# A change to a kernel

A Trainium2 kernel in raw Bass. Each change is traced through the code before it is run; then its result is given, and at the end why.

## The inputs

From the reference program:

~~~python
kernel_name = 'mk_early_fusion_d2_tok_img256_r4_790b95'
~~~

The reference program's inputs, by name, type and shape:

~~~text
x: float32 [4, 1, 1024, 64]
txt: float32 [4, 77, 64]
L0_tok_d_gamma_batched: float32 [1024, 1024]
L0_tok_Wq: float32 [64, 64]
L0_tok_bq: float32 [64]
L0_tok_Wk: float32 [64, 64]
L0_tok_bk: float32 [64]
L0_tok_Wv: float32 [64, 64]
L0_tok_bv: float32 [64]
L0_tok_Wo: float32 [64, 64]
L0_tok_bo: float32 [64]
L0_tok_prelu_a: float32 []
L0_attn_Wf: float32 [64, 512]
L0_attn_Uf: float32 [128, 512]
L0_attn_bf: float32 [512]
L0_attn_Wb: float32 [64, 512]
L0_attn_Ub: float32 [128, 512]
L0_attn_bb: float32 [512]
L0_attn_Wd: float32 [256, 512]
L0_attn_Ud: float32 [128, 512]
L0_attn_bd: float32 [512]
L0_attn_Wo: float32 [128, 64]
L0_attn_bo: float32 [64]
L0_ffn_Wr: float32 [64, 64]
L0_ffn_br: float32 [64]
L0_ffn_W1: float32 [64, 64, 128]
L0_ffn_b1: float32 [64, 128]
L0_ffn_W2: float32 [64, 128, 64]
L0_ffn_b2: float32 [64, 64]
L1_attn_W: float32 [64, 64]
L1_attn_a: float32 [128, 1]
L1_ffn_attention_mask: float32 [8, 1, 1, 1024]
L1_ffn_wr: float32 [64, 1]
L1_ffn_br: float32 [1]
L1_ffn_w1: float32 [64, 256]
L1_ffn_b1: float32 [256]
L1_ffn_w2: float32 [256, 64]
L1_ffn_b2: float32 [64]
~~~

## The kernel

This version passes the check below. Parts that the changes do not touch are left out, as marked.

~~~python
from contextlib import ExitStack
import concourse.bass as bass
import concourse.mybir as mybir
F32 = mybir.dt.float32
BF16 = mybir.dt.bfloat16
F16 = mybir.dt.float16
U32 = mybir.dt.uint32
I32 = mybir.dt.int32
ACT = mybir.ActivationFunctionType
ALU = mybir.AluOpType
AX = mybir.AxisListType
P = 128
B = 4
T_IMG = 1024
T_TXT = 77
T = T_IMG + T_TXT
D = 64
T_TILES = -(-T // P)
T_PAD = T_TILES * P
IMG_TILES = T_IMG // P
# ... lines 21 to 23 left out
BANK = 512
EPS = 1e-5
H = 128
GATES = 4
GROUP = 4
# ... lines 29 to 31 left out
FRONT = BODY
# ... lines 33 to 38 left out
        self.eng, self.sem, self.n = eng, sem, 0
# ... lines 40 to 43 left out
def setup_constants(nc, sb, c):
# ... lines 45 to 49 left out
    with nc.semaphore("zeroed") as zeroed, nc.semaphore("selected") as selected, nc.Block() as block:
        @block.gpsimd
        def _(pool):
            pool.memset(c["ident"][:, :], 0.0).then_inc(zeroed, 1)
            pool.memset(c["ident_bf"][:, :], 0.0).then_inc(zeroed, 1)
            pool.memset(c["R"][:, :, :, :], 0.0)
            pool.memset(c["ones_row"][:, :], 1.0)
            pool.wait_ge(zeroed, 2)
            for m in (c["ident"], c["ident_bf"]):
                pool.affine_select(out=m[:, :], in_=m[:, :], compare_op=ALU.not_equal, fill=1.0,
                                   base=0, pattern=[[-1, P]], channel_multiplier=1).then_inc(selected, 1)
def token_mixer(nc, a, c):
    ctx = ExitStack()
    with ctx:
        def sb(name, shape, dt=F32):
            return ctx.enter_context(nc.sbuf_tensor(name, shape, dt))
        def sem(name):
            return ctx.enter_context(nc.semaphore(name))
        HALVES = T_IMG // BANK
        R, ident, ones_row = c["R"], c["ident"], c["ones_row"]
        gamma = sb("gamma", [P, IMG_TILES, T_IMG])
        gammaT = sb("gammaT", [P, IMG_TILES, T_IMG])
        x = sb("x_rows", [P, B, IMG_TILES, D])
        xT = sb("x_cols", [D, 2, T_IMG])
        qT = sb("qT", [D, 2, T_IMG])
        kT = sb("kT", [D, 2, T_IMG])
# ... lines 76 to 78 left out
        y = sb("y_rows", [P, IMG_TILES * D])
        neg = sb("y_neg", [P, IMG_TILES * D])
        w = {n: sb("tok_" + n, [D, D]) for n in ("Wq", "Wk", "Wv", "Wo")}
        bq, bk = sb("tok_bq", [D, 1]), sb("tok_bk", [D, 1])
        bv, bo = sb("tok_bv", [P, D]), sb("tok_bo", [P, D])
        slope = sb("tok_slope", [P, 1])
        ps_a = ctx.enter_context(nc.psum_tensor("tok_a", [P, HALVES, BANK], F32))
        ps_b = ctx.enter_context(nc.psum_tensor("tok_b", [P, HALVES, BANK], F32))
        ps_ret = ctx.enter_context(nc.psum_tensor("tok_ret", [D, HALVES, BANK], F32))
# ... lines 88 to 94 stand in the diff
        ret_filled, ret_emptied = sem("ret_filled"), sem("ret_emptied")
# ... lines 96 to 104 stand in the diff
            sp.dma_start(x[:, :, :, :].rearrange("p b k d -> p (b k) d"),
                         a["x"].rearrange("b o (k p) d -> p (b o k) d", p=P)).then_inc(loaded_x, 16)
            for n in w:
                sp.dma_start(w[n][:, :], a["L0_tok_" + n]).then_inc(loaded_w, 16)
            sp.dma_start(bq[:, :], a["L0_tok_bq"].rearrange("(d o) -> d o", o=1)).then_inc(loaded_w, 16)
            sp.dma_start(bk[:, :], a["L0_tok_bk"].rearrange("(d o) -> d o", o=1)).then_inc(loaded_w, 16)
            sp.dma_start(bv[:, :], a["L0_tok_bv"].partition_broadcast(P)).then_inc(loaded_w, 16)
# ... lines 112 to 148 stand in the diff
                                             start=True, stop=True)
                        return last
                    fill(turn(b, i), project)
                if b:
                    pe.wait_ge(v_emptied, b)
                for k in range(IMG_TILES):
# ... lines 155 to 166 stand in the diff
                    last.then_inc(applied, 1)
                    return last
                for s in range(IMG_TILES):
                    def scores(ps):
                        for h in range(HALVES):
# ... lines 172 to 178 stand in the diff
                pe.wait_ge(ret_emptied, b + 1)
                if b:
                    pe.wait_ge(y_done, b)
                for k in range(IMG_TILES):
                    last = pe.matmul(ps_y[:, k * D:(k + 1) * D], retT[:, k * P:(k + 1) * P], w["Wo"][:, :],
                                     start=True, stop=True, skip_group_check=True)
# ... lines 185 to 205 stand in the diff
        @block.vector
        def _(dve):
            chain = Link(dve, link)
            dve.wait_ge(loaded_w, 16 * 10)
            for b in range(B):
# ... lines 211 to 218 stand in the diff
                    dve.tensor_tensor(scaled[:, s % 2, :], pair[n % 2][:, :, :].rearrange("p h n -> p (h n)"),
                                      gammaT[:, s, :], ALU.mult).then_inc(emptied, 1)
                dve.wait_ge(y_filled, b + 1)
                chain(dve.tensor_tensor(y[:, :].rearrange("p (k d) -> p k d", d=D),
                                        ps_y[:, :].rearrange("p (k d) -> p k d", d=D),
                                        bo[:, None, :].to_broadcast([P, IMG_TILES, D]), ALU.add))
                chain(dve.tensor_scalar(neg[:, :], y[:, :], 0.0, slope[:, :], ALU.min, ALU.mult))
                dve.scalar_tensor_tensor(R[:, b, 0:IMG_TILES, :].rearrange("p k d -> p (k d)"), y[:, :], 0.0,
                                         neg[:, :], ALU.max, ALU.add).then_inc(y_done, 1)
                dve.wait_ge(y_done, b + 1)
def layer_norm(nc, c, tag):
    ctx = ExitStack()
    with ctx:
        def sb(name, shape, dt=F32):
            return ctx.enter_context(nc.sbuf_tensor(name + tag, shape, dt))
        def sem(name):
            return ctx.enter_context(nc.semaphore(name + tag))
        R, XN, XT, ident = c["R"], c["XN"], c["XT"], c["ident"]
        rows = R[:, :, :, :].rearrange("p b k d -> p (b k) d")
# ... lines 238 to 242 left out
        ps = [ctx.enter_context(nc.psum_tensor(f"ln{i}{tag}", [P, BANK], F32)) for i in range(2)]
        link, var_done, root_done = sem("ln_link"), sem("var_done"), sem("root_done")
        normed, turned, moved = sem("normed"), sem("turned"), sem("moved")
        block = ctx.enter_context(nc.Block())
# ... lines 247 to 278 left out
        def _(act):
            act.wait_ge(var_done, 1)
            act.activation(root[:, :], var[:, :], ACT.Sqrt).then_inc(root_done, 1)
            for n in range(TURNS):
                act.wait_ge(turned, n + 1)
                act.activation(XT[:, n * TURN * P:(n + 1) * TURN * P], ps[n % 2][:, :], ACT.Copy).then_inc(moved, 1)
            act.wait_ge(moved, TURNS)
def split_weight(dve, chain, parts, src, scratch, small=None):
# ... lines 287 to 295 left out
class Stream:
    def __init__(self, nc, ctx, tag, reverse):
        def sb(name, shape, dt=F32):
            return ctx.enter_context(nc.sbuf_tensor(name + tag, shape, dt))
        def sem(name):
            return ctx.enter_context(nc.semaphore(name + tag))
# ... lines 302 to 323 left out
    def slot(self, k):
# ... lines 325 to 402 left out
def lstm(nc, a, c):
    ctx = ExitStack()
    with ctx:
        def sb(name, shape, dt=F32, ctx=ctx):
            return ctx.enter_context(nc.sbuf_tensor(name, shape, dt))
        R, XT = c["R"], c["XT"]
        COLS = FRONT + T_PAD
# ... lines 410 to 415 left out
        with ExitStack() as fin:
            def sem(name):
                return fin.enter_context(nc.semaphore(name))
# ... lines 419 to 421 left out
            ps = [fin.enter_context(nc.psum_tensor(f"dec_out{i}", [P, BANK], F32)) for i in range(2)]
            loaded, scaled, filled, added, link = sem("lo"), sem("sc"), sem("fi"), sem("ad"), sem("li")
            block = fin.enter_context(nc.Block())
            rows = R[:, :, :, :].rearrange("p b k d -> p (b k) d")
            columns = hist[:, :, :].rearrange("p b t -> p (b t)")
            @block.sync
            def _(sp):
                sp.dma_start(w_out[:, :], a["L0_attn_Wo"]).then_inc(loaded, 16)
                sp.dma_start(b_out[:, :], a["L0_attn_bo"].partition_broadcast(P)).then_inc(loaded, 16)
            @block.tensor
            def _(pe):
                pe.wait_ge(scaled, 1)
                for n in range(TURNS):
                    if n >= 2:
                        pe.wait_ge(added, n - 1)
# ... lines 437 to 440 left out
                    last.then_inc(filled, 1)
            @block.vector
            def _(dve):
# ... lines 444 to 447 left out
                for n in range(TURNS):
                    m = min(TURN, N_TILES - n * TURN)
                    part = rows[:, n * TURN:n * TURN + m, :]
                    dve.wait_ge(filled, n + 1)
                    dve.tensor_tensor(part, part, ps[n % 2][:, 0:m * D].rearrange("p (k d) -> p k d", d=D), ALU.add)\
                       .then_inc(added, 1)
                dve.wait_ge(added, TURNS)
def encoder(nc, a, c, ctx, h_last, COLS):
    def sb(name, shape, dt=F32, ctx=ctx):
        return ctx.enter_context(nc.sbuf_tensor(name, shape, dt))
# ... lines 458 to 463 left out
    bias = [sb(f"bias{d}", [P, GATES * H], BF16) for d in range(2)]
    pick = sb("pick", [P, GROUP * B], BF16)
    with ExitStack() as prep:
# ... lines 467 to 471 left out
        loaded, link = (prep.enter_context(nc.semaphore(n)) for n in ("enc_loaded", "enc_link"))
        block = prep.enter_context(nc.Block())
        @block.sync
        def _(sp):
            for d, (wn, un, bn) in enumerate(names):
                sp.dma_start(u_raw[d][:, :], a[un]).then_inc(loaded, 16)
                for h in range(2):
                    sp.dma_start(w_raw[d][h * D:(h + 1) * D, :], a[wn]).then_inc(loaded, 16)
                sp.dma_start(b_raw[d][:, :], a[bn].partition_broadcast(P)).then_inc(loaded, 16)
        @block.vector
        def _(dve):
# ... lines 483 to 500 left out
            for d in range(2):
# ... lines 502 to 512 left out
                chain(dve.tensor_copy(bias[d][0:32, :], b_raw[d][0:32, :]))
                chain(dve.tensor_copy(bias[d][32:64, :], b_raw[d][32:64, :]))
                chain(dve.tensor_copy(bias[d][64:96, :], b_raw[d][64:96, :]))
                for q in (1, 2):
                    rows = slice(32 * q, 32 * q + 32)
                    for _ in range(q):
# ... lines 519 to 525 stand in the diff
            s = streams[d]
            base = FRONT + first_t if d == 0 else FRONT + T - GROUP - first_t
            out_ifg = s.z_ifg[group % 2][:, 0:GROUP * 3 * B].rearrange("p (t n) -> p t n", t=GROUP)
            out_o = s.z_o[group % 2][:, 0:GROUP * B].rearrange("p (t n) -> p t n", t=GROUP)
            moving = [x[:, :, bass.ds(base, GROUP)].rearrange("p b t -> p t b") for x in (x12, x31)]
            for g in gates:
                out = out_ifg[:, :, g * B:(g + 1) * B] if g < 3 else out_o
                for i, m in enumerate((moving[0], moving[0], moving[1])):
# ... lines 534 to 545 left out
    def _(act):
        act.wait_ge(streams[0].tanh_done, 1)
        act.activation(h_last[:, 0, :], streams[0].tanh_c[:, :], ACT.Tanh)
        def step(t, k, j):
            for s in streams:
                s.act_step(act, t, k)
        time_loop(act, step)
# ... lines 553 to 576 left out
def decoder(nc, a, c, ctx, h_last, hist):
    def sb(name, shape, dt=F32):
        return ctx.enter_context(nc.sbuf_tensor(name, shape, dt))
    def sem(name):
        return ctx.enter_context(nc.semaphore(name))
# ... lines 582 to 584 left out
    with ExitStack() as prep:
        def psb(name, shape, dt=F32):
            return prep.enter_context(nc.sbuf_tensor(name, shape, dt))
# ... lines 588 to 594 left out
        ps = prep.enter_context(nc.psum_tensor("z_ps", [P, BANK], F32))
        loaded, link, scaled, made = (prep.enter_context(nc.semaphore(n)) for n in ("d_ld", "d_lk", "d_sc", "d_mk"))
        block = prep.enter_context(nc.Block())
        @block.sync
        def _(sp):
            sp.dma_start(u_raw[:, :], a["L0_attn_Ud"]).then_inc(loaded, 16)
            sp.dma_start(w_raw[:, :, :], a["L0_attn_Wd"].rearrange("(k p) n -> p k n", p=H)).then_inc(loaded, 16)
            with nc.allow_non_contiguous_dma(reason="512 biases, once"):
                sp.dma_start(b_raw[:, :], a["L0_attn_bd"].rearrange("(g p) -> p g", p=H)).then_inc(loaded, 16)
        @block.tensor
        def _(pe):
            pe.wait_ge(scaled, 1)
            for g in range(GATES):
                for k in range(2):
                    last = pe.matmul(ps[:, g * B:(g + 1) * B], w_raw[:, k, g * H:(g + 1) * H], h_last[:, k, :],
                                     start=(k == 0), stop=(k == 1), skip_group_check=True)
            last.then_inc(made, 1)
        @block.vector
        def _(dve):
# ... lines 614 to 628 left out
            chain(dve.tensor_tensor(z_full[:, :].rearrange("p (g b) -> p g b", b=B),
                                    ps[:, 0:GATES * B].rearrange("p (g b) -> p g b", b=B),
                                    b_raw[:, :, None].to_broadcast([H, GATES, B]), ALU.add))
# ... lines 632 to 638 stand in the diff
    def _(pe):
        def seed(group, which=(0, 1)):
            out_ifg = s.z_ifg[group % 2][:, 0:GROUP * 3 * B].rearrange("p (t n) -> p t n", t=GROUP)
            out_o = s.z_o[group % 2][:, 0:GROUP * B].rearrange("p (t n) -> p t n", t=GROUP)
            both = ((out_ifg, slice(0, 3 * B)), (out_o, slice(3 * B, 4 * B)))
            for out, cols in [both[w] for w in which]:
                for i in range(3):
                    m = z[i][:, None, cols].to_broadcast([H, GROUP, cols.stop - cols.start])
# ... lines 647 to 654 left out
    def _(act):
        act.wait_ge(s.tanh_done, 1)
        act.activation(s.h_full[:, :], s.tanh_c[:, :], ACT.Tanh)
        time_loop(act, lambda t, k, j: s.act_step(act, t, k))
# ... lines 659 to 673 left out
    def _(pool):
        for half in range(2):
            pool.memset(hist[:, 2 * half:2 * half + 2, T:], 0.0).then_inc(kept, 1)
        def keep(j, group, n):
            first = j * BODY + group * GROUP
            pool.wait_ge(s.full_done, first + n + 1)
            pool.tensor_copy(hist[:, :, bass.ds(first, n)], recent[:, group % 2, :, 0:n]).then_inc(kept, 1)
# ... lines 681 to 685 left out
E = 64
HID = 128
PAIRS = 2 * B * T
EXPERT_TILES = (PAIRS + E * (P - 1)) // P
BATCH = 4
BATCHES = 2 * -(-EXPERT_TILES // (2 * BATCH))
SLOT_TILES = BATCHES * BATCH
SLOTS = SLOT_TILES * P
SCRATCH_TILES = SLOT_TILES + 1
LEVELS = -(-(B * T) // P)
def scratch_arrays(nc, c):
    c["slots"] = [nc.dram_tensor(f"slots{k}", (SCRATCH_TILES * P, D), F32).ap() for k in range(2)]
    c["answers"] = nc.dram_tensor("answers", (SCRATCH_TILES * P, D), F32).ap()
def clear_scratch(eng, c, zeros, cleared):
    n = 0
    width = zeros.shape[1]
    for m in c["slots"]:
        flat = m.rearrange("(p k) d -> p (k d)", p=P)
        for at in range(0, SCRATCH_TILES * D, width):
            w = min(width, SCRATCH_TILES * D - at)
            eng.dma_start(flat[:, at:at + w], zeros[:, 0:w]).then_inc(cleared, 16)
            n += 1
    eng.dma_start(c["answers"][SLOTS:, :], zeros[:, 0:D]).then_inc(cleared, 16)
    return n + 1
def experts(nc, a, c):
    ctx = ExitStack()
    with ctx:
        def sb(name, shape, dt=F32, ctx=ctx):
            return ctx.enter_context(nc.sbuf_tensor(name, shape, dt))
        slot = sb("slot", [P, 2, N_TILES], U32)
        gate = sb("gate", [P, 2, N_TILES])
# ... lines 717 to 726 stand in the diff
    with ctx:
        def sb(name, shape, dt=F32):
            return ctx.enter_context(nc.sbuf_tensor(name, shape, dt))
        def sem(name):
            return ctx.enter_context(nc.semaphore(name))
# ... lines 732 to 742 left out
        before = sb("before", [P, P], BF16)
# ... lines 744 to 759 left out
        ps = [ctx.enter_context(nc.psum_tensor(f"route{i}", [P, BANK], F32)) for i in range(2)]
        loaded, built, filled, read = sem("r_loaded"), sem("r_built"), sem("r_filled"), sem("r_read")
        masks, link, exp_in, exp_out, sent = sem("masks"), sem("r_link"), sem("exp_in"), sem("exp_out"), sem("sent")
        block = ctx.enter_context(nc.Block())
# ... lines 764 to 766 left out
        def _(sp):
            sp.dma_start(wr[:, :], a["L0_ffn_Wr"]).then_inc(loaded, 16)
            sp.dma_start(br[:, :], a["L0_ffn_br"].partition_broadcast(P)).then_inc(loaded, 16)
            sp.wait_ge(sent, 1)
            with nc.allow_non_contiguous_dma(reason="one number per slot tile, once"):
                sp.dma_start(owner[0:1, 0:P], own_i[:, 0:1]).then_inc(loaded, 16)
                sp.dma_start(owner[0:1, P:SLOT_TILES], own_i[0:SLOT_TILES - P, 1:2]).then_inc(loaded, 16)
            sp.wait_ge(loaded, 64)
# ... lines 775 to 787 left out
        def _(pe):
            pe.wait_ge(loaded, 32)
            for n in range(TURNS):
# ... lines 791 to 796 left out
                last.then_inc(filled, 1)
            pe.wait_ge(masks, 1)
            for m in range(2 * TURNS):
# ... lines 800 to 802 left out
                pe.matmul(ps[(TURNS + m) % 2][:, 0:rhs.shape[1]], (before if m % 2 else ones)[:, :], rhs,
                          start=True, stop=True).then_inc(filled, 1)
        @block.scalar
        def _(act):
            act.wait_ge(exp_in, 1)
            act.activation(g2, g2, ACT.Exp).then_inc(exp_out, 1)
        @block.vector
        def _(dve):
# ... lines 811 to 817 left out
            for n in range(TURNS):
                k = len(range(N_TILES)[tiles(n)])
                dve.wait_ge(filled, n + 1)
# ... lines 821 to 845 left out
            for m in range(2 * TURNS):
                n = m // 2
                k = len(range(N_TILES)[tiles(n)])
                dve.wait_ge(filled, TURNS + m + 1)
                dve.tensor_copy((place if m % 2 else total)[:, tiles(n), :],
                                ps[(TURNS + m) % 2][:, 0:k * E].rearrange("p (k e) -> p k e", e=E)).then_inc(read, 1)
# ... lines 852 to 879 left out
            for k in range(2):
                chain(dve.tensor_tensor(room[:, :, :], place[:, :, :], hot[k][:, :, :], ALU.mult))
                chain(dve.tensor_reduce(slot_f[:, k, :], room[:, :, :], AX.X, ALU.add))
# ... lines 883 to 889 stand in the diff
            return ctx.enter_context(nc.sbuf_tensor(name, shape, dt))
        def sem(name):
# ... lines 892 to 913 stand in the diff
                for k in range(2):
                    if i:
                        pool.wait_ge(done[k], 16 * i)
                    pool.indirect_dma_start(c["slots"][k], bass.IndirectOffsetOnAxis(ap=slot[:, k, i:i + 1], axis=0),
# ... lines 918 to 921 left out
        def _(pe):
            def turn(n):
                if n >= 2:
                    pe.wait_ge(moved, n - 1)
# ... lines 926 to 932 stand in the diff
                    turn(n + 1)
                pe.wait_ge(moved, n + 1)
                if n >= 2:
                    pe.wait_ge(added, n - 1)
                for j in range(BATCH):
                    last = pe.matmul(psO[n % 2][:, j * D:(j + 1) * D], mixT[:, n % 2, j * P:(j + 1) * P], b2[:, :],
                                     start=True, stop=True, skip_group_check=True)
                last.then_inc(filled, 1)
        @block.scalar
        def _(act):
            for n in range(TURNS):
                act.wait_ge(turned, n + 1)
                if n >= 2:
                    act.wait_ge(filled, n - 1)
                act.activation(mixT[:, n % 2, :], psT[n % 2][0:E, :], ACT.Copy).then_inc(moved, 1)
        @block.vector
        def _(dve):
            for n in range(TURNS):
                part = rows[:, n * BATCH:(n + 1) * BATCH, :]
                dve.wait_ge(filled, n + 1)
# ... lines 953 to 959 stand in the diff
            return ctx.enter_context(nc.sbuf_tensor(name, shape, dt))
# ... lines 961 to 966 stand in the diff
        w1_now = sb("w1_now", [D + 1, 2, BATCH, HID])
        hid = sb("hid", [HID, 2, BATCH * P])
        res = sb("res", [P, 2, BATCH, D])
# ... lines 970 to 972 left out
        loaded = [sem(f"x_loaded{i}") for i in range(2)]
        added = sem("x_added")
# ... lines 975 to 977 left out
        hid_filled = sem("x_hid")
# ... lines 979 to 983 left out
        dst = c["answers"][0:SLOTS, :].rearrange("(n k p) d -> p n k d", p=P, k=BATCH)
        block = ctx.enter_context(nc.Block())
        def early(n):
            return isinstance(n, int) and n < 2
        def pipeline(eng, *parts):
            def turn(m, h):
                for lag, step in parts:
                    shift, half = divmod(h - lag, 2)
                    n = 2 * (m + shift) + half
                    if not isinstance(n, int) or 0 <= n < BATCHES:
                        step(n, half, m + shift)
# ... lines 995 to 1003 left out
        def _(sp):
            def load(n, h, m):
                if not early(n):
                    sp.wait_ge(added, n)
                for k in range(2):
                    sp.dma_start(raw[k][:, h, :, :], src[k][:, bass.ds(n, 1), :, :][:, 0, :, :])\
                      .then_inc(loaded[h], 16)
            pipeline(sp, (0, load))
        @block.vector
        def _(dve):
            def add(n, h, m):
# ... lines 1015 to 1017 left out
                dve.tensor_tensor(rows[:, h, :, 0:D], raw[0][:, h, :, :], raw[1][:, h, :, :], ALU.add).then_inc(added, 1)
            def relu(n, h, m):
                dve.wait_ge(hid_filled, n + 1)
# ... lines 1021 to 1036 stand in the diff
                pe.wait_ge(added, n + 2)
                if not early(n):
                    pe.wait_ge(moved, n - 1)
                for j in range(BATCH):
                    last = pe.transpose(psX[h][:, j * P:(j + 1) * P], rows[:, h, j, :], ident[:, :])
                last.then_inc(turned, 1)
            def hidden(n, h, m):
# ... lines 1044 to 1048 left out
                last.then_inc(hid_filled, 1)
# ... lines 1050 to 1060 left out
        def _(act):
            def move(n, h, m):
                act.wait_ge(turned, n + 1)
                if not early(n):
                    act.wait_ge(hid_filled, n - 1)
                act.activation(cols[0:D, h, :], psX[h][0:D, :], ACT.Copy).then_inc(moved, 1)
# ... lines 1067 to 1078 left out
def gather_answers(nc, c, slot, gate):
    ctx = ExitStack()
    with ctx:
        rows = c["R"][:, :, :, :].rearrange("p b k d -> p (b k) d")
# ... lines 1083 to 1085 left out
        fetched = [ctx.enter_context(nc.semaphore(f"fetched{i}")) for i in range(CHUNKS)]
        link = ctx.enter_context(nc.semaphore("g_link"))
        block = ctx.enter_context(nc.Block())
        @block.gpsimd
        def _(pool):
            for i in range(N_TILES):
                for k in range(2):
                    pool.indirect_dma_start(got[:, k, i, :], None, c["answers"],
                                            bass.IndirectOffsetOnAxis(ap=slot[:, k, i:i + 1], axis=0))\
                        .then_inc(fetched[i // PER], 16)
# ... lines 1096 to 1108 left out
def graph_attention(nc, a, c):
    ctx = ExitStack()
    with ctx:
        def sb(name, shape, dt=F32):
            return ctx.enter_context(nc.sbuf_tensor(name, shape, dt))
        def sem(name):
            return ctx.enter_context(nc.semaphore(name))
        XT, ident = c["XT"], c["ident"]
        rows = c["R"][:, :, :, :].rearrange("p b k d -> p (b k) d")
# ... lines 1118 to 1127 left out
        tmp = sb("ga_tmp", [P, T])
# ... lines 1129 to 1137 left out
        wide = ctx.enter_context(nc.psum_tensor("ga_wide", [P, len(CH), BANK], F32))
        ps = [ctx.enter_context(nc.psum_tensor(f"ga_ps{i}", [P, BANK], F32)) for i in range(2)]
        loaded, link = sem("ga_loaded"), sem("ga_link")
        filled, read = sem("ga_filled"), sem("ga_read")
# ... lines 1142 to 1145 left out
        block = ctx.enter_context(nc.Block())
        HT = 7
        H_TURNS = -(-N_TILES // HT)
# ... lines 1149 to 1153 left out
        def _(sp):
            sp.dma_start(w[:, 0:D], a["L1_attn_W"]).then_inc(loaded, 16)
            for i in range(2):
                sp.dma_start(av[:, i:i + 1], a["L1_attn_a"][i * D:(i + 1) * D, :]).then_inc(loaded, 16)
        @block.tensor
        def _(pe):
            pe.wait_ge(loaded, 48)
            pe.transpose(ps[0][0:D, 0:D], w[:, 0:D], ident[0:D, 0:D]).then_inc(filled, 1)
# ... lines 1162 to 1183 left out
            turn = 2 + H_TURNS
# ... lines 1185 to 1230 left out
        def _(dve):
# ... lines 1232 to 1261 left out
            turn = 2 + H_TURNS
# ... lines 1263 to 1278 left out
            for b in range(B):
# ... lines 1280 to 1288 left out
                turn = finish(b, turn)
FFN = 4 * D
KEPT = int(0.5 * T) - 1
def depths(nc, a, c):
    ctx = ExitStack()
    with ctx:
        def sb(name, shape, dt=F32):
            return ctx.enter_context(nc.sbuf_tensor(name, shape, dt))
        def sem(name):
            return ctx.enter_context(nc.semaphore(name))
        XT, XN, ident = c["XT"], c["XN"], c["ident"]
        rows = c["R"][:, :, :, :].rearrange("p b k d -> p (b k) d")
        HALVES = FFN // P
        wr, br = sb("md_wr", [D, 1]), sb("md_br", [P, 1])
        wr_rep = sb("md_rep", [D, P])
        w1, b1 = sb("md_w1", [D, FFN]), sb("md_b1", [P, HALVES])
        w2, b2 = sb("md_w2", [P, HALVES, D]), sb("md_b2", [P, D])
# ... lines 1306 to 1318 left out
        ps = [ctx.enter_context(nc.psum_tensor(f"md_ps{i}", [P, BANK], F32)) for i in range(2)]
# ... lines 1320 to 1322 left out
        loaded, link, built = sem("md_loaded"), sem("md_link"), sem("md_built")
        rep_done, filled, read = sem("md_rep_s"), sem("md_filled"), sem("md_read")
        cols_done, cleared = sem("md_cols"), sem("md_cleared")
        h_filled, h_read, y_filled, y_read = sem("md_hf"), sem("md_hr"), sem("md_yf"), sem("md_yr")
        block = ctx.enter_context(nc.Block())
        @block.sync
        def _(sp):
            sp.dma_start(wr[:, :], a["L1_ffn_wr"]).then_inc(loaded, 16)
            sp.dma_start(br[:, :], a["L1_ffn_br"].partition_broadcast(P)).then_inc(loaded, 16)
            sp.dma_start(w1[:, :], a["L1_ffn_w1"]).then_inc(loaded, 16)
            sp.dma_start(w2[:, :, :], a["L1_ffn_w2"].rearrange("(k p) d -> p k d", p=P)).then_inc(loaded, 16)
            sp.dma_start(b2[:, :], a["L1_ffn_b2"].partition_broadcast(P)).then_inc(loaded, 16)
            with nc.allow_non_contiguous_dma(reason="256 biases, once"):
                sp.dma_start(b1[:, :], a["L1_ffn_b1"].rearrange("(k p) -> p k", p=P)).then_inc(loaded, 16)
        @block.gpsimd
        def _(pool):
            for m in (earlier, later):
                pool.memset(m[:, :], 1.0).then_inc(built, 1)
            pool.wait_ge(built, 2)
            for m, s in ((earlier, 1), (later, -1)):
                pool.affine_select(out=m[:, :], in_=m[:, :], compare_op=ALU.is_gt, fill=0.0, base=0,
                                   pattern=[[-s, P]], channel_multiplier=s).then_inc(built, 1)
        @block.tensor
        def _(pe):
            pe.wait_ge(rep_done, 1)
            for n, (s, e) in enumerate(CH):
                if n >= 2:
                    pe.wait_ge(read, n - 1)
                pe.matmul(ps[n % 2][:, 0:e - s], wr_rep[:, :], XT[0:D, s:e], start=True, stop=True).then_inc(filled, 1)
            pe.wait_ge(read, len(CH))
            flat = wide[:, :, :].rearrange("p b t -> p (b t)")
# ... lines 1354 to 1374 left out
        def _(act):
            act.wait_ge(loaded, 16 * 6)
            flat = wide[:, :, :].rearrange("p b t -> p (b t)")
            for n, (s, e) in enumerate(CH):
                act.wait_ge(filled, n + 1)
                act.activation(flat[:, s:e], ps[n % 2][:, 0:e - s], ACT.Identity, bias=br[:, :]).then_inc(read, 1)
# ... lines 1381 to 1387 left out
        def _(dve):
# ... lines 1389 to 1414 left out
            for n in range(Y_TURNS):
# ... lines 1416 to 1418 left out
                dve.tensor_tensor(y[:, sl, :], psY[n % 2][:, 0:m * D].rearrange("p (k d) -> p k d", d=D),
                                  b2[:, None, :].to_broadcast([P, m, D]), ALU.add).then_inc(y_read, 1)
# ... lines 1421 to 1423 left out
_INS = ['x', 'txt', 'L0_tok_d_gamma_batched', 'L0_tok_Wq', 'L0_tok_bq', 'L0_tok_Wk', 'L0_tok_bk', 'L0_tok_Wv',
        'L0_tok_bv', 'L0_tok_Wo', 'L0_tok_bo', 'L0_tok_prelu_a', 'L0_attn_Wf', 'L0_attn_Uf', 'L0_attn_bf',
        'L0_attn_Wb', 'L0_attn_Ub', 'L0_attn_bb', 'L0_attn_Wd', 'L0_attn_Ud', 'L0_attn_bd', 'L0_attn_Wo',
        'L0_attn_bo', 'L0_ffn_Wr', 'L0_ffn_br', 'L0_ffn_W1', 'L0_ffn_b1', 'L0_ffn_W2', 'L0_ffn_b2', 'L1_attn_W',
        'L1_attn_a', 'L1_ffn_wr', 'L1_ffn_br', 'L1_ffn_w1', 'L1_ffn_b1', 'L1_ffn_w2', 'L1_ffn_b2']
def program(nc, a, out, stages=99, start=None):
    with ExitStack() as ctx:
        def sb(name, shape, dt=F32):
            return ctx.enter_context(nc.sbuf_tensor(name, shape, dt))
        c = {}
# ... lines 1434 to 1459 stand in the diff
        @block.sync
        def _(sp):
            for b in range(B):
                sp.dma_start(c["R"][:, b, 0:IMG_TILES, :], src[b, 0:T_IMG, :].rearrange("(k p) d -> p k d", p=P)).then_inc(done, 16)
                sp.dma_start(c["R"][0:LAST_ROWS, b, T_TILES - 1, :], src[b, T_IMG:T, :]).then_inc(done, 16)
            sp.wait_ge(done, 16 * 2 * B)
def store(nc, c, out):
    with nc.semaphore("stored") as stored, nc.Block() as block:
        @block.sync
        def _(sp):
            for b in range(B):
                sp.dma_start(out[b, 0:T_IMG, :].rearrange("(k p) d -> p k d", p=P), c["R"][:, b, 0:IMG_TILES, :])\
                  .then_inc(stored, 16)
                sp.dma_start(out[b, T_IMG:T, :], c["R"][0:LAST_ROWS, b, T_TILES - 1, :]).then_inc(stored, 16)
            sp.wait_ge(stored, 16 * 2 * B)
# ... lines 1475 to 1490 left out
~~~

## The check

Each version is built for the chip and then run in the instruction-level simulator with its race detector on. The run must end, and the outputs must be finite and agree with the reference within bounds. A version can fail by a data race, a semaphore race, a deadlock, NaN or inf, wrong values, a read of memory that it has not written, or a refusal by the build. The simulator fills memory that was never written with NaN and refuses most reads of bytes that still belong to an earlier tile. The race detector takes semaphore waits and drains, with what follows from them, as order. Queue order serves between TensorE's matmuls and transposes, except in the row-tile case below; on another engine it does not order a compute instruction's write after an earlier compute instruction's read, whatever the distance. It also counts as data races, when nothing orders them, two engines on one PSUM bank and 32-partition quadrant, reads included; two matmuls from different row tiles of one tiling mode into one bank and quadrant; and two Pool instructions in which different Q7 cores both read or both write the same 16 partitions, the cores being counted from each operand's start partition. A wait on an engine's compute instruction covers its earlier compute instructions. Most reads of SBUF or PSUM bytes last written under another tensor's name are refused, padding included.

## Change 1, to the kernel above

~~~diff
--- before.py
+++ after.py
@@ -88,7 +88,8 @@
         ps_v = ctx.enter_context(nc.psum_tensor("tok_v", [P, BANK], F32))
         ps_y = ctx.enter_context(nc.psum_tensor("tok_y", [P, BANK], F32))
         pair = (ps_a, ps_b)
-        loaded_x, loaded_w, loaded_g = sem("loaded_x"), sem("loaded_w"), sem("loaded_g")
+        loaded_x, loaded_w = sem("loaded_x"), sem("loaded_w")
+        loaded_g = [sem(f"loaded_g{k}") for k in range(IMG_TILES)]
         filled = sem("filled")
         emptied = sem("emptied")
         v_filled, v_emptied = sem("v_filled"), sem("v_emptied")
@@ -96,9 +97,12 @@
         y_filled, y_done = sem("y_filled"), sem("y_done")
         applied = sem("applied")
         link = sem("tok_link")
-        PER_B = 3 + IMG_TILES
+        COLS, Q, K, SCORES = 0, 1, 2, 3
+        PER_B = SCORES + IMG_TILES
         def turn(b, i):
-            return IMG_TILES + b * PER_B + i
+            return i + b * PER_B + (IMG_TILES if b or i >= SCORES else 0)
+        def gamma_turn(k):
+            return SCORES + k
         block = ctx.enter_context(nc.Block())
         @block.sync
         def _(sp):
@@ -112,37 +116,32 @@
             sp.dma_start(bo[:, :], a["L0_tok_bo"].partition_broadcast(P)).then_inc(loaded_w, 16)
             sp.dma_start(slope[:, :], a["L0_tok_prelu_a"].partition_broadcast(P)).then_inc(loaded_w, 16)
             sp.dma_start(R[0:LAST_ROWS, :, T_TILES - 1, :], a["txt"].rearrange("b p d -> p b d")).then_inc(loaded_w, 16)
-            sp.wait_ge(loaded_w, 16 * 10)
-        @block.gpsimd
-        def _(pool):
             g = a["L0_tok_d_gamma_batched"].rearrange("(k p) s -> p k s", p=P)
             for k in range(IMG_TILES):
-                pool.dma_start(gamma[:, k, :], g[:, k, :]).then_inc(loaded_g, 16)
-            pool.wait_ge(loaded_g, 16 * IMG_TILES)
+                sp.dma_start(gamma[:, k, :], g[:, k, :]).then_inc(loaded_g[k], 16)
+            sp.wait_ge(loaded_w, 16 * 10)
         @block.tensor
         def _(pe):
             def fill(n, make):
                 if n >= 2:
                     pe.wait_ge(emptied, n - 1)
                 make(pair[n % 2]).then_inc(filled, 1)
-            pe.wait_ge(loaded_g, 16 * IMG_TILES)
-            for s in range(IMG_TILES):
+            def turn_gamma(k):
                 def gammas(ps):
-                    for k in range(IMG_TILES):
-                        last = pe.transpose(ps[:, k // 4, (k % 4) * P:(k % 4 + 1) * P],
+                    for s in range(IMG_TILES):
+                        last = pe.transpose(ps[:, s // 4, (s % 4) * P:(s % 4 + 1) * P],
                                             gamma[:, k, s * P:(s + 1) * P], ident[:, :])
                     return last
-                fill(s, gammas)
-            pe.wait_ge(loaded_x, 16)
-            pe.wait_ge(loaded_w, 16 * 10)
-            for b in range(B):
+                pe.wait_ge(loaded_g[k], 16)
+                fill(gamma_turn(k), gammas)
+            def project_tokens(b):
                 def columns(ps):
                     for k in range(IMG_TILES):
                         last = pe.transpose(ps[0:D, k // 4, (k % 4) * P:(k % 4 + 1) * P], x[:, b, k, :], ident[:, :])
                     return last
-                fill(turn(b, 0), columns)
-                pe.wait_ge(emptied, turn(b, 0) + 1)
-                for i, n in ((1, "Wq"), (2, "Wk")):
+                fill(turn(b, COLS), columns)
+                pe.wait_ge(emptied, turn(b, COLS) + 1)
+                for i, n in ((Q, "Wq"), (K, "Wk")):
                     def project(ps):
                         for h in range(HALVES):
                             last = pe.matmul(ps[0:D, h, :], w[n][:, :], xT[:, b % 2, h * BANK:(h + 1) * BANK],
@@ -155,12 +154,20 @@
                     last = pe.matmul(ps_v[:, k * D:(k + 1) * D], xT[:, b % 2, k * P:(k + 1) * P], w["Wv"][:, :],
                                      start=True, stop=True, skip_group_check=True)
                 last.then_inc(v_filled, 1)
-                pe.wait_ge(emptied, turn(b, 2) + 1)
+            pe.wait_ge(loaded_x, 16)
+            pe.wait_ge(loaded_w, 16 * 10)
+            project_tokens(0)
+            for k in range(IMG_TILES):
+                turn_gamma(k)
+            for b in range(B):
+                if b:
+                    project_tokens(b)
+                pe.wait_ge(emptied, turn(b, K) + 1)
                 pe.wait_ge(v_emptied, b + 1)
                 if b:
                     pe.wait_ge(ret_emptied, b)
                 def apply(s):
-                    pe.wait_ge(emptied, turn(b, 3 + s) + 1)
+                    pe.wait_ge(emptied, turn(b, SCORES + s) + 1)
                     for h in range(HALVES):
                         last = pe.matmul(ps_ret[:, h, :], v[:, b % 2, s, :], scaled[:, s % 2, h * BANK:(h + 1) * BANK],
                                          start=(s == 0), stop=(s == IMG_TILES - 1))
@@ -172,7 +179,7 @@
                             last = pe.matmul(ps[:, h, :], kT[:, b % 2, s * P:(s + 1) * P],
                                              qT[:, b % 2, h * BANK:(h + 1) * BANK], start=True, stop=True)
                         return last
-                    fill(turn(b, 3 + s), scores)
+                    fill(turn(b, SCORES + s), scores)
                     if s:
                         apply(s - 1)
                 apply(IMG_TILES - 1)
@@ -185,21 +192,25 @@
                 last.then_inc(y_filled, 1)
         @block.scalar
         def _(act):
-            for s in range(IMG_TILES):
-                act.wait_ge(filled, s + 1)
-                act.activation(gammaT[:, s, :], pair[s % 2][:, :, :].rearrange("p h n -> p (h n)"),
-                               ACT.Copy).then_inc(emptied, 1)
+            def flat(n, parts=P):
+                return pair[n % 2][0:parts, :, :].rearrange("p h n -> p (h n)")
+            act.wait_ge(loaded_w, 16 * 10)
             for b in range(B):
                 if b >= 2:
                     act.wait_ge(v_filled, b - 1)
-                act.wait_ge(filled, turn(b, 0) + 1)
-                act.activation(xT[:, b % 2, :], pair[turn(b, 0) % 2][0:D, :, :].rearrange("p h n -> p (h n)"),
-                               ACT.Copy).then_inc(emptied, 1)
-                act.wait_ge(loaded_w, 16 * 10)
-                for i, (dst, bias) in ((1, (qT, bq)), (2, (kT, bk))):
-                    act.wait_ge(filled, turn(b, i) + 1)
-                    act.activation(dst[:, b % 2, :], pair[turn(b, i) % 2][0:D, :, :].rearrange("p h n -> p (h n)"),
-                                   ACT.Identity, bias=bias[:, :]).then_inc(emptied, 1)
+                n = turn(b, COLS)
+                act.wait_ge(filled, n + 1)
+                act.activation(xT[:, b % 2, :], flat(n, D), ACT.Copy).then_inc(emptied, 1)
+                for i, (dst, bias) in ((Q, (qT, bq)), (K, (kT, bk))):
+                    n = turn(b, i)
+                    act.wait_ge(filled, n + 1)
+                    act.activation(dst[:, b % 2, :], flat(n, D), ACT.Identity, bias=bias[:, :]).then_inc(emptied, 1)
+                if b == 0:
+                    for k in range(IMG_TILES):
+                        n = gamma_turn(k)
+                        act.wait_ge(filled, n + 1)
+                        act.activation(gammaT[:, :, k * P:(k + 1) * P],
+                                       flat(n).rearrange("p (s t) -> p s t", t=P), ACT.Copy).then_inc(emptied, 1)
                 act.wait_ge(applied, IMG_TILES * (b + 1))
                 act.activation(retT[:, :], ps_ret[:, :, :].rearrange("p h n -> p (h n)"), ACT.Copy)\
                    .then_inc(ret_emptied, 1)
@@ -211,8 +222,10 @@
                 dve.wait_ge(v_filled, b + 1)
                 dve.tensor_tensor(v[:, b % 2, :, :], ps_v[:, :].rearrange("p (k d) -> p k d", d=D),
                                   bv[:, None, :].to_broadcast([P, IMG_TILES, D]), ALU.add).then_inc(v_emptied, 1)
+                if b == 0:
+                    dve.wait_ge(emptied, gamma_turn(IMG_TILES))
                 for s in range(IMG_TILES):
-                    n = turn(b, 3 + s)
+                    n = turn(b, SCORES + s)
                     dve.wait_ge(filled, n + 1)
                     if IMG_TILES * b + s >= 2:
                         dve.wait_ge(applied, IMG_TILES * b + s - 1)
@@ -519,7 +532,17 @@
                         chain(dve.tensor_tensor(b_raw[d][rows, :], b_raw[d][rows, :], bias[d][rows, :], ALU.subtract))
                         chain(dve.tensor_copy(bias[d][rows, :], b_raw[d][rows, :]))
     streams = [Stream(nc, ctx, "_fwd", False), Stream(nc, ctx, "_bwd", True)]
+    zeros = sb("zeros", [P, 2048])
+    zeroed, cleared = (ctx.enter_context(nc.semaphore(n)) for n in ("zeros_made", "cleared"))
     block = ctx.enter_context(nc.Block())
+    @block.gpsimd
+    def _(pool):
+        pool.memset(zeros[:, :], 0.0).then_inc(zeroed, 1)
+    @block.sync
+    def _(sp):
+        sp.wait_ge(zeroed, 1)
+        n = clear_scratch(sp, c, zeros, cleared)
+        sp.wait_ge(cleared, 16 * n)
     @block.tensor
     def _(pe):
         def seed(d, group, first_t, gates):
@@ -632,7 +655,16 @@
             split_weight(dve, chain, [t[:, :] for t in z], z_full[:, :], z_rest[:, :])
     s = Stream(nc, ctx, "_dec", False)
     kept = sem("kept")
+    expert_weights = sem("expert_weights")
     block = ctx.enter_context(nc.Block())
+    @block.sync
+    def _(sp):
+        sp.dma_start(c["w1"][0:D, :, :], a["L0_ffn_W1"].rearrange("e d h -> d e h")).then_inc(expert_weights, 16)
+        sp.dma_start(c["w1"][D:D + 1, :, :], a["L0_ffn_b1"].rearrange("(o e) h -> o e h", o=1))\
+          .then_inc(expert_weights, 16)
+        sp.dma_start(c["w2"][:, :, :], a["L0_ffn_W2"].rearrange("e h d -> h e d")).then_inc(expert_weights, 16)
+        sp.dma_start(c["b2"][:, :], a["L0_ffn_b2"]).then_inc(expert_weights, 16)
+        sp.wait_ge(expert_weights, 64)
     def full(t, k):
         return recent[:, k // GROUP % 2, :, k % GROUP]
     @block.tensor
@@ -717,10 +749,8 @@
         combine = sb("combine", [P, N_TILES, E])
         owner = sb("owner", [1, SLOT_TILES], I32)
         route(nc, a, c, slot, gate, combine, owner)
-        w1 = sb("w1_all", [D + 1, E, HID])
-        w2 = sb("w2_all", [HID, E, D])
-        scatter_rows(nc, a, c, slot, combine, w1, w2)
-        run_experts(nc, c, owner, w1, w2)
+        scatter_rows(nc, c, slot, combine)
+        run_experts(nc, c, owner)
         gather_answers(nc, c, slot, gate)
 def route(nc, a, c, slot, gate, combine, owner):
     ctx = ExitStack()
@@ -883,7 +913,7 @@
                 rim = slot_f[:, k, T_TILES - 1::T_TILES]
                 chain(dve.tensor_scalar(rim, rim, spare[:, :], None, ALU.add))
             chain(dve.tensor_copy(slot[:, :, :], slot_f[:, :, :]))
-def scatter_rows(nc, a, c, slot, combine, w1, w2):
+def scatter_rows(nc, c, slot, combine):
     ctx = ExitStack()
     with ctx:
         def sb(name, shape, dt=F32):
@@ -892,22 +922,14 @@
             return ctx.enter_context(nc.semaphore(name))
         rows = c["R"][:, :, :, :].rearrange("p b k d -> p (b k) d")
         XN, ident = c["XN"], c["ident"]
-        b2 = sb("b2_all", [E, D])
+        b2 = c["b2"]
         mixT = sb("mixT", [E, 2, BATCH * P])
         TURNS = N_TILES // BATCH
         psT = [ctx.enter_context(nc.psum_tensor(f"mixT{i}", [P, BANK], F32)) for i in range(2)]
         psO = [ctx.enter_context(nc.psum_tensor(f"mixO{i}", [P, BANK], F32)) for i in range(2)]
-        loaded, weights = sem("s_loaded"), sem("s_weights")
         turned, moved, filled, added = sem("s_turned"), sem("s_moved"), sem("s_filled"), sem("s_added")
         done = [sem(f"scattered{k}") for k in range(2)]
         block = ctx.enter_context(nc.Block())
-        @block.sync
-        def _(sp):
-            sp.dma_start(b2[:, :], a["L0_ffn_b2"]).then_inc(loaded, 16)
-            sp.dma_start(w1[0:D, :, :], a["L0_ffn_W1"].rearrange("e d h -> d e h")).then_inc(weights, 16)
-            sp.dma_start(w1[D:D + 1, :, :], a["L0_ffn_b1"].rearrange("(o e) h -> o e h", o=1)).then_inc(weights, 16)
-            sp.dma_start(w2[:, :, :], a["L0_ffn_W2"].rearrange("e h d -> h e d")).then_inc(weights, 16)
-            sp.wait_ge(weights, 48)
         @block.gpsimd
         def _(pool):
             for i in range(N_TILES):
@@ -926,7 +948,6 @@
                 for j in range(BATCH):
                     last = pe.transpose(psT[n % 2][0:E, j * P:(j + 1) * P], combine[:, n * BATCH + j, :], ident[:, :])
                 last.then_inc(turned, 1)
-            pe.wait_ge(loaded, 16)
             turn(0)
             for n in range(TURNS):
                 if n + 1 < TURNS:
@@ -953,7 +974,7 @@
                 dve.tensor_tensor(part, part, psO[n % 2][:, 0:BATCH * D].rearrange("p (k d) -> p k d", d=D), ALU.add)\
                    .then_inc(added, 1)
             dve.wait_ge(added, TURNS)
-def run_experts(nc, c, owner, w1, w2):
+def run_experts(nc, c, owner):
     ctx = ExitStack()
     with ctx:
         def sb(name, shape, dt=F32):
@@ -961,6 +982,7 @@
         def sem(name):
             return ctx.enter_context(nc.semaphore(name))
         ident = c["ident"]
+        w1, w2 = c["w1"], c["w2"]
         raw = [sb(f"raw{k}", [P, 2, BATCH, D]) for k in range(2)]
         rows = sb("slot_rows", [P, 2, BATCH, P])
         cols = sb("slot_cols", [D + 1, 2, BATCH * P])
@@ -1021,16 +1043,19 @@
                 if not early(n):
                     dve.wait_ge(res_filled, n - 1)
                 dve.tensor_scalar(hid[:, h, :], psH[h][:, :], 0.0, None, ALU.max).then_inc(relued, 1)
+            dve.memset(rows[:, :, :, D:], 0.0)
+            dve.memset(cols[D:D + 1, :, :], 1.0).then_inc(added, 1)
+            pipeline(dve, (0, add), (2, relu))
+        @block.gpsimd
+        def _(pool):
             def pick(n, h, m):
                 if not early(n):
-                    dve.wait_ge(hid_filled, n - 1)
+                    pool.wait_ge(hid_filled, n - 1)
                 for j in range(BATCH):
-                    e = dve.value_load(owner[0:1, bass.ds(n * BATCH + j, 1)], min_val=0, max_val=E - 1)
-                    last = dve.tensor_copy(w1_now[:, h, j, :], w1[:, bass.ds(e, 1), :][:, 0, :])
+                    e = pool.value_load(owner[0:1, bass.ds(n * BATCH + j, 1)], min_val=0, max_val=E - 1)
+                    last = pool.tensor_copy(w1_now[:, h, j, :], w1[:, bass.ds(e, 1), :][:, 0, :])
                 last.then_inc(picked, 1)
-            dve.memset(rows[:, :, :, D:], 0.0)
-            dve.memset(cols[D:D + 1, :, :], 1.0).then_inc(added, 1)
-            pipeline(dve, (0, add), (0, pick), (2, relu))
+            pipeline(pool, (0, pick))
         @block.tensor
         def _(pe):
             def columns(n, h, m):
@@ -1434,26 +1459,20 @@
         setup_constants(nc, sb, c)
         c["XN"] = sb("XN", [P, N_TILES, 2, D])
         scratch_arrays(nc, c)
-        with ExitStack() as tmp:
-            zeros = tmp.enter_context(nc.sbuf_tensor("zeros", [P, 2048], F32))
-            zd = tmp.enter_context(nc.semaphore("zd")); cleared = tmp.enter_context(nc.semaphore("cleared"))
-            with nc.Block() as block:
-                @block.vector
-                def _(dve):
-                    dve.memset(zeros[:, :], 0.0).then_inc(zd, 1)
-                @block.sync
-                def _(sp):
-                    sp.wait_ge(zd, 1)
-                    n = clear_scratch(sp, c, zeros, cleared)
-                    sp.wait_ge(cleared, 16 * n)
-        run = [lambda: token_mixer(nc, a, c), lambda: (layer_norm(nc, c, "_1"), lstm(nc, a, c))]
-        run += [lambda: (layer_norm(nc, c, "_2"), experts(nc, a, c)), lambda: (layer_norm(nc, c, "_3"), graph_attention(nc, a, c)),
-                lambda: (layer_norm(nc, c, "_4"), depths(nc, a, c))]
-        for i, f in enumerate(run[:stages]):
+        def stage(i, f):
             if start is None or i > start[0]:
-                f()
+                if i < stages:
+                    f()
             elif i == start[0]:
                 load_rows(nc, start[1], c)
+        stage(0, lambda: token_mixer(nc, a, c))
+        with ExitStack() as held:
+            for name, shape in (("w1", [D + 1, E, HID]), ("w2", [HID, E, D]), ("b2", [E, D])):
+                c[name] = held.enter_context(nc.sbuf_tensor("expert_" + name, shape, F32))
+            stage(1, lambda: (layer_norm(nc, c, "_1"), lstm(nc, a, c)))
+            stage(2, lambda: (layer_norm(nc, c, "_2"), experts(nc, a, c)))
+        stage(3, lambda: (layer_norm(nc, c, "_3"), graph_attention(nc, a, c)))
+        stage(4, lambda: (layer_norm(nc, c, "_4"), depths(nc, a, c)))
         store(nc, c, out)
 def load_rows(nc, src, c):
     with nc.semaphore("ldr") as done, nc.Block() as block:
~~~

### Trace

1. Hunks in order.
- token_mixer: `loaded_g` becomes eight semaphores; `turn` is renumbered and `gamma_turn(k)` added; gamma loads move from gpsimd to sync; gamma transposes go per source row block, after batch 0's projections; scalar mirrors that order; vector gains `dve.wait_ge(emptied, gamma_turn(IMG_TILES))`.
- encoder: `zeros` [P, 2048], semaphores `zeros_made` and `cleared`, a gpsimd block and a sync block that clear the DRAM scratch.
- decoder: a sync block loads `c["w1"]`, `c["w2"]`, `c["b2"]`, semaphore `expert_weights`.
- experts, scatter_rows, run_experts: weights come from `c`; loads and their waits go; `pick` moves from vector to gpsimd.
- program: the first clear goes; `expert_*` tensors are held over stages 1 and 2.

2. Turn numbers. PER_B = 3 + 8 = 11. turn(0,0..2) = 0, 1, 2; gamma_turn 3..10; turn(0,3) = 3 + 8 = 11, through turn(0,10) = 18; turn(1,0) = 0 + 11 + 8 = 19, turn(1,3) = 22; turn(3,10) = 10 + 33 + 8 = 51. The numbering is contiguous. Tensor order: columns 0, Q 1, K 2, V matmuls, gammas 3..10, scores 11..18, then 19. It matches the numbers.

3. `emptied` has two incrementers, scalar and vector. Can a wait be met by different increments? Scalar posts 0..10 (value 11), vector posts 11..18 (19), scalar 19..21. Vector's first post follows `filled` >= 12, and fill(11) waits `emptied` >= 10, not 11. So fill 11 may finish while scalar's turn 10 is still pending; vector could then post before scalar. The added `wait_ge(emptied, gamma_turn(8))` = wait 11 closes that, and orders all gammaT writes before the first multiply. At the other end, scalar's turn 19 needs `filled` >= 20, and fill(19) waits `emptied` >= 18. Before it, tensor ran apply(7), which waits turn(0,10) + 1 = 19. So vector's last post is in before scalar's next. Likewise turn 22 on vector: `pe.wait_ge(emptied, turn(b, K) + 1)` = 22 precedes scores. Closed.

4. PSUM pair use. Turn 3 writes ps_b and waits `emptied` >= 2, thus turn 1 was read. `project_tokens` for b = 1 issues fill(19) into ps_b after 18 emptied, i.e. turn 17. ps_a and ps_b are separate tensors, two banks each. ps_v: `v_emptied` >= b before refill. ps_y [P, 512] stays one bank. Nothing crosses.

5. Gamma transposition. Block (k, s) of gamma goes to columns s*128 of ps, [128 columns of block s in the partitions, 128 rows of block k]. Old form: gammaT[:, s, k*P:(k+1)*P] = transpose(gamma[:, k, s block]). New scalar copy writes gammaT[:, :, k*P:(k+1)*P] from flat viewed p s t: the same element. For [8, 128] out and in shapes agree. Each `loaded_g[k]` has one DMA and a wait of 16. Sync's last wait covers only `loaded_w`, but tensor waits all eight gammas, so the loads are complete before the block ends. `loaded_w` wait of 160: four weights, bq, bk, bv, bo, slope, txt = 10. Good.

6. Scalar: xT for b uses `v_filled` >= b - 1 for the slot; unchanged. For b = 1, xT slot 1 is new. qT and kT slots for b = 2 were read by scores of b = 0; scalar had waited `applied` >= 8(b+1). After batch 0 scalar waits `applied` >= 8, then retT. Order kept. retT against the previous y matmuls: ret copy for b needs `applied` 8(b+1), posted after tensor's earlier y matmuls, in order. Fine.

7. Encoder clear. `zeros` memset by gpsimd, waited by sync through `zeroed`; the sync block waits all clears with `cleared` >= 16 n. Size: 2048 * 4 = 8 KiB per partition. Does the encoder block already hold a gpsimd or sync function? Lines 553 to 576 are left out, and they may hold pool work for the encoder; two registrations in one Block cannot be decided from the printed lines. Are the names free? `zeros` as a tensor was used in program before and is now gone there; `c` is a parameter of encoder. Clears finish before scatter in stage 2, and gather reads `answers` later. The spare row `answers[SLOTS:]` is included. No accesses to the scratch occur in between.

8. Decoder loads. w1 rows 0..63 and row 64, w2, b2: four DMAs, wait 64. The w2 view [HID, E, D] and b2 [E, D] keep their shapes. Does any non-contiguous refusal arise? W1 "e d h -> d e h" has a contiguous last dim, as in the removed lines.

9. Space. w1 is 64*128*4 = 32 KiB, w2 64*64*4 = 16 KiB, b2 256 B: 48.25 KiB now live across the LSTM and route. In the LSTM: R is 4*9*64*4 = 9 KiB, XN 36*2*64*4 = 18 KiB, XT about 4*1101*4 = 17.2 KiB or more. hist and the encoder's x12, x31 tables and streams lie in left-out lines, so the total cannot be formed. In route: combine 9 KiB, several [P, 36, 64] tables of 9 KiB each. Token_mixer (gamma 32, gammaT 32, x 8, three [D, 2, 1024] of 8 KiB) runs before `held`.

10. `pick` on gpsimd. Reads `owner`, w1 [65 partitions], writes w1_now: SBUF only, so no PSUM problem. `pool.value_load` on gpsimd with a dynamic slice of `owner`. hid_filled >= n - 1 for slot reuse: n = 2 waits 1, batch 0's hidden done. Tensor's hidden presumably waits `picked`, a line left out; `picked` is still incremented once per batch by one engine. Did `picked` order anything else? Previously vector's picked also implied earlier vector instructions, such as the `added` memset of cols row 64; but columns waits `added` >= n + 2, which counts memset plus n + 1 adds, so tensor has that already. Rows memset precedes cols memset on vector, so the post covers it.

11. Does vector lose a wait with pick? add(n) writes rows[:, h], read by transposes of n - 2; lines 1015 to 1017 hold its waits, unprinted. Pick's `hid_filled` >= n - 1 ran after add in each turn, so add(n) had from pick(n - 1) only `hid_filled` >= n - 2, i.e. batches through n - 3. For n = 2, pick(1) is early and waits for nothing, so add needs its own `turned` wait there. relu(n) waits `hid_filled` n + 1 itself and `res_filled` n - 1. Nothing is lost.

12. Consecutive Pool copies: w1_now[:, h, j] for different j, different bytes; different cores work on their own 16 partitions from start partition 0 on both sides, 65 partitions. No instruction reads another core's output. For the WAR on w1_now at slot h, the wait names tensor's completion. `last` posts `picked` and on Pool covers the earlier copies, by the check's rule on waits.

13. The pipeline with one part, `(0, pick)`: lag 0, the same shape as sync's `(0, load)`. In a dynamic loop Pool now joins; lines 995 to 1003 hold the loop and any engine-specific register work, unprinted. `hid_filled` waits with a dynamic n are as on vector. Deadlock: pick(n) needs hidden(n - 2), which needs pick(n - 2). Clear. At block end Pool's last copies are consumed by tensor.

14. scatter_rows: `pe.wait_ge(loaded, 16)` and `weights` 48 go; b2 was awaited in the decoder's block under `expert_b2`. w1, w2 likewise. Could `expert_*` be overlapped by another tensor? `held` closes after experts.

15. Weighing. The riskiest new access is vector's multiply by gammaT with its posts to `emptied`, closed by `dve.wait_ge(emptied, gamma_turn(IMG_TILES))`. What stays open is space with 48.25 KiB held through the LSTM and route, and the unseen block functions. The printed lines show no fault, so a pass is forecast.

Verdict before the run: it passes the check (chance of passing: 77 in 100).

### Result

The version passed the check.

## Why change 1 passed

A near version failed with a data race:

~~~text
RaceCondition: Single-core race (core 0)
READ(gammaT) without proper synchronization with prior op WRITE(gammaT) which is Activation instruction #11, but this READ is only synchronized with Activation instructions through #10.
Prior Instruction I-577 : ACT Activation wait:S[filled]>=11 out=[dt.float32@gammaT_set+896:[[8192, 128], [1024, 8], [1, 128]]] in=[dt.float32@tok_a_set:[[1024, 128], [1, 1024]], 0, 1, 0] func=ActivationFunctionType.Copy  update:S[emptied]++1
[cut]
~~~

From that version to this one (the hunks that bear on the fault; 9 others are left out):

~~~diff
--- before.py
+++ after.py
@@ -223,4 +223,6 @@
                 dve.tensor_tensor(v[:, b % 2, :, :], ps_v[:, :].rearrange("p (k d) -> p k d", d=D),
                                   bv[:, None, :].to_broadcast([P, IMG_TILES, D]), ALU.add).then_inc(v_emptied, 1)
+                if b == 0:
+                    dve.wait_ge(emptied, gamma_turn(IMG_TILES))
                 for s in range(IMG_TILES):
                     n = turn(b, SCORES + s)
~~~

The place most easily broken was the order of the `gammaT` writes before vector's first multiply. In the kernel before the change the gamma turns came first, and `pe.wait_ge(emptied, turn(b, 2) + 1)`, 11 for batch 0, put all eight copies ahead of the scores. Now the gammas are turns 3 to 10, and the corresponding `pe.wait_ge(emptied, turn(b, K) + 1)` is only 3. Score turn 11 goes through `fill`, which waits `emptied` >= 10, so vector's `filled` >= 12 proves scalar's first ten activations only.

The eleventh, gamma block 7, waits `filled` >= 11 and writes `gammaT` from element 7 * 128 = 896. The near version's message names exactly that write: "Activation instruction #11", `gammaT_set+896`, `wait:S[filled]>=11`, with the read synchronized "through #10". The line it lacked, `dve.wait_ge(emptied, gamma_turn(IMG_TILES))`, waits 3 + 8 = 11 and covers it. Vector itself cannot have supplied that count, since its first `emptied` post comes after this wait. The rule is the check's: between two engines an order exists only through semaphore waits or drains and what follows from them. The message shows it applied.

On a chip. No chip run of this version is shown, and a pass in the simulator leaves that open.

The trace in hindsight. Step 3 decided it: 10 from `fill`, 11 from the added wait, and the early post of `emptied` that the same line holds back. Recounted, its numbers hold, but some names are wrong. Step 14 has b2 awaited under `expert_b2`, which is the tensor's name: the wait is `sp.wait_ge(expert_weights, 64)`. Step 7's "spare row" `answers[SLOTS:]` is a tile of 128 rows. The pass settles the doubts of step 9 (48.25 KiB held through the LSTM and route) and step 7 (a second gpsimd or sync function in the encoder's block). Steps 10, 11 and 13 rested on left-out lines: "presumably waits `picked`", the waits of `add`, and the loop inside `pipeline`; the pass agrees with them in the simulator.

To carry over. When producer turns are moved between others on a two-buffer rotation, count what the consumer's wait proves: filling turn n shows only n - 1 drains, so the last drain written to SBUF needs a wait of its own.
